# A change to a kernel

A Trainium2 kernel in raw Bass. Each change is traced through the code before it is run; then its result is given, and at the end why.

## The inputs

The reference program's inputs, by name, type and shape:

~~~text
x: float32 [8, 256, 128]
ctx_1024: float32 [8, 1601, 128]
itok_BxSx64_0_2047: int32 [8, 256, 64]
L0_xattn_Wq: float32 [128, 128]
L0_xattn_bq: float32 [128]
L0_xattn_Wkv: float32 [128, 256]
L0_xattn_bkv: float32 [256]
L0_xattn_Wo: float32 [128, 128]
L0_xattn_bo: float32 [128]
L0_ffn_w1: float32 [8, 352, 128]
L0_ffn_w2: float32 [8, 128, 352]
L0_ffn_w3: float32 [8, 352, 128]
L0_ffn_new_w1: float32 [1, 352, 128]
L0_ffn_new_w2: float32 [1, 128, 352]
L0_ffn_new_w3: float32 [1, 352, 128]
L0_ffn_gate_weight: float32 [8, 128]
L0_ffn_new_gate_weight: float32 [1, 128]
L0_ffn_gate_bias: float32 [1]
L1_xattn_W_q: float32 [128, 128]
L1_xattn_W_kv_down: float32 [128, 128]
L1_xattn_W_kv_up: float32 [256, 128]
L1_xattn_W_out: float32 [128, 128]
L1_ffn_gate_w: float32 [8, 128]
L1_ffn_w_gate: float32 [8, 128, 176]
L1_ffn_w_up: float32 [8, 128, 176]
L1_ffn_w_down: float32 [8, 176, 128]
L1_ffn_sw_gate: float32 [128, 176]
L1_ffn_sw_up: float32 [128, 176]
L1_ffn_sw_down: float32 [176, 128]
L1_ffn_shared_gate_w: float32 [1, 128]
~~~

## The kernel

This version passes the check below. Parts that the changes do not touch are left out, as marked.

~~~python
import numpy as np
import concourse.bass as bass
from concourse import mybir
from contextlib import ExitStack
P = 128
NB, NQ, D = 8, 256, 128
NS = NQ // P
NK = 1601
NK1 = 256
NIDX = 64
H, HD = 16, 8
NP = H // 2
SLOT = 64
KC = (NK + P - 1) // P
KLAST = NK - (KC - 1) * P
KC1 = NK1 // P
V1 = HD + 1
QPART = (0, 1, 2, 0, 1, 0)
KPART = (0, 0, 0, 1, 1, 2)
NT = len(QPART)
KROWS = NT * HD
MROWS = KROWS + 3
SCALE = float(HD) ** -0.5
EPS = 1e-5
NE = 9
I0, I1 = 352, 176
F0, F1 = NE * I0, NE * I1
NC0 = (F0 + P - 1) // P
J0 = 3
TAIL = I1 - P
NT1 = (NE + 1) // 2
NEG = -1e30
NPS = 6
NHID, NTH = 6, 2
QW, QG = 8, 4
QD = 32
TWO_ONES = float(np.array([1.0, 1.0], np.float32).view(np.uint16)[1::2].copy().view(np.float32)[0])
NM = 4
KM = (NK + NM - 1) // NM
MMAX = 512
def rows(c, total):
    return min(P, total - c * P)
def build(nc, x, ctx_in, itok, Wq, bq, Wkv, bkv, Wo, bo, w1, w2, w3, nw1, nw2, nw3, gw, ngw, gb,
          Wq1, Wd1, Wu1, Wout1, gw1, wg, wu, wd, swg, swu, swd, sgw, out):
    f32, bf16, i32, u32 = mybir.dt.float32, mybir.dt.bfloat16, mybir.dt.int32, mybir.dt.uint32
    ALU, ACT, AX = mybir.AluOpType, mybir.ActivationFunctionType, mybir.AxisListType.X
    k_parts = nc.dram_tensor("k_parts", [2, 3, P, NK], bf16, kind="Internal").ap()
    k1_parts = nc.dram_tensor("k1_parts", [3, P, NK1], bf16, kind="Internal").ap()
    with ExitStack() as es:
        def sb(name, shape, dt=f32):
            return es.enter_context(nc.sbuf_tensor(name, shape, dt))
        def psum(name, width):
            return es.enter_context(nc.psum_tensor(name, [P, width], f32))
# ... lines 54 to 90 left out
        ctx_sb, ctxT = sb("ctx_sb", [P, KC, D]), sb("ctxT", [P, NK])
        cT = sb("cT", [P, NK1])
        qs, qres = sb("qs", [P, NS, H, HD]), sb("qres", [P, NS, H, HD])
        qst = sb("qst", [P, NS, H, SLOT], bf16)
        qa = sb("qa", [P, NP, NS, P], bf16)
        mx = sb("mx", [P, 2, NS, 2, NM])
        mx1 = sb("mx1", [P, NP, 2, NS])
        nm, nmr = sb("nm", [P, 2, NS, 2]), sb("nmr", [P, NS, 2])
        probs = sb("probs", [P, NPS, 512])
        th, up, hid = sb("th", [P, NTH, NQ]), sb("up", [P, NTH, NQ]), sb("hid", [P, NHID, NQ])
        iota_i = hid[:, 0, 0:P].bitcast(i32)
        gT_nat = [hid[0:NE, 1 + k, 0:P] for k in range(2)]
        oT = sb("oT", [P, NQ])
        raw = sb("raw", [P, NS, H, V1])
        att, attT = sb("att", [P, NS, H, HD]), sb("attT", [P, NQ])
        rec = sb("rec", [P, NS, H])
        att1, rec1 = att, rec
        xqT = att[:, :, :, :].rearrange("p s h d -> p (s h d)")
        idx_i, idx_f = sb("idx_i", [P, NS, NIDX], i32), sb("idx_f", [P, NS, NIDX])
# ... lines 110 to 121 left out
        bs = [psum(f"b{k}", 512) for k in range(3)]
        ob = psum("ob", 512)
        quarter = [um[:, 512 * k:512 * (k + 1)] for k in range(4)]
        def sem(name):
            return es.enter_context(nc.semaphore(name))
        ctx_in_s, x_in, idx_in, k1st_in = (sem(n) for n in ("ctx_in", "x_in", "idx_in", "k1st_in"))
        kst_in = [sem(f"kst_in{c}") for c in range(NP // 2)]
        kw_done, out_stored = sem("kw_done"), sem("out_stored")
        mv_ready, rstd_ready, ln_ready = (sem(n) for n in ("mv_ready", "rstd_ready", "ln_ready"))
        xb_ready, acc_done, out_ready = (sem(n) for n in ("xb_ready", "acc_done", "out_ready"))
        f_psum, f_read, m_psum, u_read = (sem(n) for n in ("f_psum", "f_read", "m_psum", "u_read"))
        nm_ready, m_ready, pv_done, oT_ready, at_ready = (sem(n) for n in ("nm_ready", "m_ready", "pv_done", "oT_ready", "at_ready"))
        m1_ready, mulp, at1_ready = (sem(n) for n in ("m1_ready", "mulp", "at1_ready"))
        qres_ready, qst_ready, qres1_ready, qst1_ready = (sem(n) for n in ("qres_ready", "qst_ready", "qres1_ready", "qst1_ready"))
        idxf_ready, idxt_ready, idxc_ready, onehot_ready, onediff_ready, mask_ready = (
            sem(n) for n in ("idxf_ready", "idxt_ready", "idxc_ready", "onehot_ready", "onediff_ready", "mask_ready"))
        lz_ready, le_ready, rt_ready = sem("lz_ready"), sem("le_ready"), sem("rt_ready")
        gu_ready, th_ready, gt_done, hid_ready = (sem(n) for n in ("gu_ready", "th_ready", "gt_done", "hid_ready"))
        kf_ready, kp0_ready, kres_ready, kp1_ready, kp_ready = (sem(n) for n in ("kf_ready", "kp0_ready", "kres_ready", "kp1_ready", "kp_ready"))
# ... lines 141 to 144 left out
            def __init__(self, eng, s):
                self.eng, self.s, self.n = eng, s, 0
            def do(self, ins):
                self.n += 1
                ins.then_inc(self.s, 1)
            def wait(self):
                self.eng.wait_ge(self.s, self.n)
            def link(self, ins):
                self.do(ins)
                self.wait()
# ... lines 155 to 174 left out
        PARTS = NS * NM
        NH0 = NP * PARTS
        NG = (KC + 1) // 2
        NGB = NP * NG
        O_AT, C_AT = 1, 2
        NCNT = P // QW
        def chunks(j):
            return range(2 * j, min(2 * j + 2, KC))
        chunk0 = [(0, e, j) for e in range(NE) for j in range(J0)]
        chunk1 = []
# ... lines 185 to 188 left out
        CH = chunk0 + chunk1
        NCH = len(CH)
        def chunk_rows(u):
            l, e, j = CH[u]
            if l == 0:
                return min(P, I0 - j * P)
            return P if e < NE else (SLOT + TAIL if 2 * (e - NE) + 1 < NE else TAIL)
        def down_pieces(l, e):
            if l == 0:
                return [(chunk0.index((0, e, j)), 0, min(P, I0 - j * P), 2 * e + j if j < J0 - 1 else len(whole) + e) for j in range(J0)]
            o = SLOT * (e % 2)
            tail = NE + e // 2
            return [(len(chunk0) + chunk1.index((1, e, 0)), 0, P, e), (len(chunk0) + chunk1.index((1, tail, 0)), o, o + TAIL, tail)]
        F_NEED = {"s0": 2, "s1": 2, "ctx": 1, "key": 1, "val": 1, "lat": 1, "kv1": 1, "all0": 1, "q0": 1, "c0": 1, "cnt": 1,
                  "all1": 1, "q1": 1, "w1": 1, "c1": 1}
        M_NEED = {"part": 2, "pair1": 2, "xT4": 1, "pq0": 1, "mq": 1, "aT0": 1, "o0": 1, "xT1": 1, "gate0": 1, "xT2": 1, "pq1": 1,
                  "aT1": 1, "o1": 1, "xT3": 1, "gate1": 1, "dn": 1}
        SERIAL = ("key", "n4a", "n1a", "n2a", "n3a", "le0", "le1")
        def order():
            at = []
            def put(t, kind, b, n=0):
                at.append((t, len(at), kind, b, n))
            for b in range(NB):
                own, prep, chain = NGB * b, NGB * (b - 1), NGB * (b + 1)
                put(prep + 9, "ldx", b)
                put(prep + 9, "ldc", b)
                for n in range(4):
                    put(prep + 10 + 4.5 * n, "ctx", b, n)
                    put(prep + 12.4 + 4.5 * n, "key", b, n)
                    put(prep + 46.2 + 1.2 * n, "val", b, n)
                for c in range(NP // 2):
                    put(max(prep + 33, prep + 14 * c + 15), "rel", b, c)
                for d, kind in ((35.4, "n4"), (36.9, "n4a"), (37.9, "xT4"), (45.6, "pq0"), (50.6, "lat"), (51.0, "idx")):
                    put(prep + d, kind, b)
                for n in range(2):
                    put(prep + 49.6 + 0.6 * n, "all0", b, n)
                for k in range(NH0):
                    put(own - 5.2 + 0.42 * k if k < 12 else own + 0.82 * (k - 12) + 0.1, "part", b, k)
                for p in range(NP):
                    put(own + NG * p - (0.8 if p == 0 else 4.2), "q0", b, p)
                for g in range(NGB):
                    put(own + g, "s0", b, g)
                    put(own + g + 2.3, "w0", b, g)
                for p in range(NP):
                    put(own + NG * (p + 1) + O_AT + 0.4, "ev0", b, p)
                    put(own + NG * (p + 1) + C_AT + 0.2, "c0", b, p)
                for n in range(P // QG):
                    put(own + 1.5 * n + 0.6, "df", b, n)
                for n in range(NCNT):
                    put(own + 3 * n + 4.1, "eq", b, n)
                    put(own + 3 * n + 5.6, "cnt", b, n)
                put(own + 46.0, "key", b, 4)
                put(own + 49.7, "kv1", b)
                for d, kind in ((3.0, "nm0"), (3.6, "aT0"), (4.5, "o0"), (4.6, "n1"), (5.6, "n1a"), (6.2, "xT1"), (7.0, "gate0"), (8.0, "le0"), (8.6, "rt0"),
                                (10.0, "msk"), (12.0, "mq"), (28.0, "n2"), (28.9, "n2a"), (29.4, "xT2"), (30.1, "pq1")):
                    put(chain + d, kind, b)
                for u in range(len(chunk0)):
                    put(chain + 8.0 + u / 1.5, "gu", b, u)
                    put(chain + 8.8 + u / 1.5, "hd", b, u)
                for e in range(NE):
                    put(chain + 8.8 + (J0 * e + 2) / 1.5 + 0.5, "dn", b, e)
                for n in range(2):
                    put(chain + 32.4 + 0.7 * n, "all1", b, n)
                for p in range(NP):
                    for d, kind in ((0, "pair1"), (1.9, "q1"), (2.7, "s1"), (3.2, "mu"), (5.0, "w1"), (5.9, "c1")):
                        put(chain + 33.8 + 1.3 * p + d, kind, b, p)
                for d, kind in ((49.4, "nm1"), (50.3, "aT1"), (51.0, "o1"), (51.1, "n3"), (52.1, "n3a"), (52.7, "xT3"), (53.4, "gate1"), (54.2, "le1"), (54.8, "rt1")):
                    put(chain + d, kind, b)
                for v in range(len(chunk1)):
                    put(chain + 53.6 + v / 1.5, "gu", b, len(chunk0) + v)
                    put(chain + 54.4 + v / 1.5, "hd", b, len(chunk0) + v)
                for e in range(NE):
                    v = chunk1.index((1, e, 0))
                    put(chain + 54.4 + v / 1.5 + 0.5, "dn", b, NE + e)
                put(chain + 54.4 + (len(chunk1) - 1) / 1.5 + 0.6, "out", b)
            at.sort(key=lambda v: (v[0], v[1]))
            return [(kind, b, n) for _, _, kind, b, n in at]
        EV = order()
        fill, slot, rel, place, u_free, serial = {}, {}, {}, {}, {}, {}
        nfill = nslot = nrel = 0
        for ev in EV:
            kind, b, n = ev
            if kind in F_NEED:
                fill[ev] = nfill
# ... lines 273 to 283 left out
        for ev in EV:
# ... lines 285 to 296 left out
        def norm_no(kind, b):
            return count[kind + "a", b, 0]
        @block.sync
        def _(sp):
            def load_ctx(b):
                sp.dma_start(ctx_sb[:, 0:KC - 1, :],
                             ctx_in[b:b + 1, 0:(KC - 1) * P, :].rearrange("a (c p) d -> p (a c) d", p=P)).then_inc(ctx_in_s, 16)
                sp.dma_start(ctx_sb[0:KLAST, KC - 1, :],
                             ctx_in[b:b + 1, (KC - 1) * P:NK, :].rearrange("a k d -> (a k) d")).then_inc(ctx_in_s, 16)
            sp.dma_start(w1_nat[:, 0:22, :], w1.rearrange("e i d -> (e i) d").rearrange("(c p) d -> p c d", p=P)).then_inc(w_in, 16)
            sp.dma_start(w1_nat[:, 22:24, :], nw1[0, 0:256, :].rearrange("(c p) d -> p c d", p=P)).then_inc(w_in, 16)
            sp.dma_start(w1_nat[0:96, 24, :], nw1[0, 256:I0, :]).then_inc(w_in, 16)
# ... lines 309 to 344 left out
            for kind, b, n in EV:
# ... lines 346 to 393 left out
                elif kind == "out":
                    sp.wait_ge(out_ready, b + 1)
                    sp.dma_start(out[b:b + 1].rearrange("a (s p) d -> p (a s) d", p=P), xs[b % 3][:, :, :]).then_inc(out_stored, 16)
            sp.wait_ge(out_stored, 16 * NB)
        @block.tensor
        def _(pe):
            def keep_clock(n, bank=quarter[1]):
                for _ in range(n):
                    pe.matmul(bank, identb[:, :], identb[:, :].unsqueeze(1).to_broadcast([P, 4, P]), start=True, stop=True)
            def context_T(bank, g):
                for c in range(4 * g, min(4 * g + 4, KC)):
                    kn = rows(c, NK)
                    m = pe.transpose(bank[:, (c % 4) * P:(c % 4) * P + kn], ctx_sb[0:kn, c, :], ident[0:kn, 0:kn])
                return m
            def halves_T(bank, src):
                for s in range(NS):
                    m = pe.transpose(bank[:, s * P:(s + 1) * P], src(s), ident[:, :])
                return m
            def project(bank, src, w):
                for s in range(NS):
                    m = pe.matmul(bank[:, s * P:(s + 1) * P], src[:, s * P:(s + 1) * P], w, start=True, stop=True)
                return m
            def gate(bank, l):
                for s in range(NS):
                    m = pe.matmul(bank[:, s * NE:(s + 1) * NE], xnT[l][:, s * P:(s + 1) * P], gT[l][:, :], start=True, stop=True)
                return m
            def all_queries(bank, q, half):
                for k in range(8):
                    p, s = divmod(half * 8 + k, NS)
                    m = pe.transpose(bank[:, k * P:(k + 1) * P], q[:, s, 2 * p:2 * p + 2, :].rearrange("p h r -> p (h r)"), identb[:, :])
                return m
            def pair_queries(bank, q, p):
                for s in range(NS):
                    m = pe.transpose(bank[:, s * P:(s + 1) * P], q[:, s, 2 * p:2 * p + 2, :].rearrange("p h r -> p (h r)"), identb[:, :])
                return m
            def combine(bank, o):
                for s in range(NS):
                    m = pe.matmul(bank[:, s * 2 * V1:(s + 1) * 2 * V1], o[:, s * P:(s + 1) * P], comb[:, :], start=True, stop=True)
                return m
            def free_fill(e):
                if e >= 3:
                    pe.wait_ge(f_read, e - 2)
                return bs[e % 3][:, :]
            def free_slot(ev):
                if u_free[ev] > 0:
                    pe.wait_ge(u_read, u_free[ev])
                return quarter[place[ev][0]]
            def max_part(b, k):
# ... lines 442 to 445 left out
                if k % (4 * PARTS) == 0:
                    pe.wait_ge(f_read, fill["all0", b, p // 4] + 1)
                free_slot(("part", b, k))
                own = [quarter[q] for q in place["part", b, k]]
                n = min(KM, NK - j * KM)
                for hh in range(2):
                    o = SLOT * hh
                    m = pe.matmul(own[hh][:, 0:n], qa[o:o + SLOT, p, s, :], kst[o:o + SLOT, p, j * KM:j * KM + n], start=True, stop=True)
                m.then_inc(m_psum, 1)
            def scores(b, g):
                p, j = divmod(g, NG)
                e = fill["s0", b, g]
                if j == 0:
                    pe.wait_ge(f_read, fill["q0", b, p] + 1)
                own = [free_fill(e), free_fill(e + 1)]
                for c in chunks(j):
                    kn = rows(c, NK)
                    for hh in range(2):
                        o = SLOT * hh
                        m = pe.matmul(own[hh][0:kn, (c % 2) * NQ:(c % 2 + 1) * NQ], kst[o:o + SLOT, p, c * P:c * P + kn],
                                      qp[o:o + SLOT, p % 2, :], start=True, stop=True)
                        if c == chunks(j)[-1]:
                            m.then_inc(f_psum, 1)
            def weigh(b, g):
                p, j = divmod(g, NG)
# ... lines 471 to 481 left out
            def max_pair(b, p):
                free_slot(("pair1", b, p))
                own = [quarter[q] for q in place["pair1", b, p]]
                if p == 0:
                    pe.wait_ge(k1st_in, 16 * 2 * NT * (b + 1))
                    pe.wait_ge(u_read, rel["mq", b, 0] + 1)
                pe.wait_ge(f_read, fill["all1", b, p // 4] + 1)
                for hh in range(2):
                    pe.matmul(own[hh], identb[:, :], maskq[:, :, :].rearrange("p s k -> p (s k)"), start=True, stop=False)
                for s in range(NS):
                    for hh in range(2):
                        o = SLOT * hh
                        m = pe.matmul(own[hh][:, s * NK1:(s + 1) * NK1], qa1[o:o + SLOT, p, s, :], k1st[o:o + SLOT, p, :],
                                      start=False, stop=(s == NS - 1))
                m.then_inc(m_psum, 1)
            def scores1(b, p):
                e = fill["s1", b, p]
                pe.wait_ge(f_read, fill["q1", b, p] + 1)
                own = [free_fill(e), free_fill(e + 1)]
                for hh in range(2):
# ... lines 502 to 509 left out
            def weigh1(b, p):
                bank = free_fill(fill["w1", b, p])
                pe.wait_ge(mulp, 2 * (NP * b + p) + 2)
                for c in range(KC1):
                    for hh in range(2):
                        q = QD * (2 * hh + c)
                        v = c * H * V1 + (2 * p + hh) * V1
                        m = pe.matmul(bank[q:q + QD, 0:NQ], v1_all[:, v:v + QD], probs1[:, (2 * p + hh) % 4, c * NQ:(c + 1) * NQ],
                                      start=True, stop=True, tile_position=(0, q))
                m.then_inc(f_psum, 1)
            def gate_up(b, u):
                l, e, j = CH[u]
                n = chunk_rows(u)
                if l == 0 and u == 0:
                    pe.wait_ge(u_read, rel["xT1", b, 0] + 1)
                if u == len(chunk0):
                    pe.wait_ge(u_read, rel["xT3", b, 0] + 1)
                g = free_slot(("gu", b, u))
                if b == 0 and u == len(chunk0):
# ... lines 529 to 532 left out
            def down(b, e):
                l, own = divmod(e, NE)
                bank = free_slot(("dn", b, e))
                pieces = down_pieces(l, own)
                pe.wait_ge(hid_ready, NCH * b + max(u for u, _, _, _ in pieces) + 1)
                w = (w2T, wd_sb)[l]
                for s in range(NS):
                    for k, (u, r0, r1, at) in enumerate(pieces):
                        m = pe.matmul(bank[:, s * P:(s + 1) * P], hid[r0:r1, (NCH * b + u) % NHID, s * P:(s + 1) * P], w[r0:r1, at, :],
                                      start=(k == 0), stop=(k == len(pieces) - 1))
                m.then_inc(m_psum, 1)
# ... lines 544 to 560 left out
            for ev in EV:
# ... lines 562 to 643 left out
                elif kind in ("xT1", "xT2", "xT3"):
                    bank = free_slot(ev)
                    pe.wait_ge(ln_ready, norm_no("n" + kind[-1], b))
                    halves_T(bank, lambda s: xn[:, s, :]).then_inc(m_psum, 1)
                elif kind == "gate0":
                    bank = free_slot(ev)
                    pe.wait_ge(u_read, rel["xT1", b, 0] + 1)
                    gate(bank, 0).then_inc(m_psum, 1)
                elif kind == "pq1":
                    bank = free_slot(ev)
                    pe.wait_ge(u_read, rel["xT2", b, 0] + 1)
                    project(bank, xnT[0], wq1T[:, :]).then_inc(m_psum, 1)
                elif kind == "all1":
                    bank = free_fill(fill[ev])
# ... lines 658 to 669 left out
                elif kind == "c1":
                    bank = free_fill(fill[ev])
                    pe.wait_ge(f_read, fill["w1", b, n] + 1)
                    combine(bank, oT1).then_inc(f_psum, 1)
                elif kind == "aT1":
                    bank = free_slot(ev)
                    pe.wait_ge(at1_ready, b + 1)
                    halves_T(bank, lambda s: att1[:, s, :, :].rearrange("p h d -> p (h d)")).then_inc(m_psum, 1)
                elif kind == "o1":
                    bank = free_slot(ev)
                    pe.wait_ge(u_read, rel["aT1", b, 0] + 1)
                    project(bank, attT, wo1T[:, :]).then_inc(m_psum, 1)
                elif kind == "gate1":
                    bank = free_slot(ev)
                    pe.wait_ge(u_read, rel["xT3", b, 0] + 1)
                    gate(bank, 1).then_inc(m_psum, 1)
        @block.scalar
        def _(act):
            def copy(o, i):
                return act.activation(o, i, ACT.Copy)
            for g, (dst, srcs) in enumerate(stages):
                if g % 2 == 1:
                    act.wait_ge(stage_psum, g + 1)
                    np_, w = dst.shape
                    copy(dst, quarter[g % 4][0:np_, 0:w]).then_inc(stage_act, 1)
            act.wait_ge(stage_psum, len(stages))
            act.wait_ge(w2_in, 16 * 8)
            act.wait_ge(pre_dve, 9)
            for ev in EV:
                kind, b, n = ev
                if kind in F_NEED:
                    e = fill[ev]
                    bank = bs[e % 3][:, :]
                    act.wait_ge(f_psum, e + 1)
                if kind == "s0":
                    p, j = divmod(n, NG)
                    kn, w = rows(2 * j, NK), NQ * len(chunks(j))
                    own = NGB * b + n
                    if own >= 3:
                        act.wait_ge(pv_done, own - 2)
                    for hh in range(2):
                        act.wait_ge(f_psum, e + hh + 1)
                        act.activation(probs[0:kn, (2 * own + hh) % NPS, 0:w], bs[(e + hh) % 3][0:kn, 0:w], ACT.Exp).then_inc(f_read, 1)
                elif kind == "gu":
                    own, nr = NCH * b + n, chunk_rows(n)
                    act.wait_ge(gu_ready, own + 1)
                    if own >= NTH:
                        act.wait_ge(hid_ready, own - NTH + 1)
                    act.activation(th[0:nr, own % NTH, :], quarter[place[ev][0]][0:nr, 0:NQ], ACT.Tanh, scale=0.5).then_inc(th_ready, 1)
                    copy(up[0:nr, own % NTH, :], quarter[place[ev][0]][0:nr, NQ:2 * NQ]).then_inc(th_ready, 1)
                elif kind == "ev0":
                    act.wait_ge(pv_done, NGB * b + NG * (n + 1))
                    copy(oT[:, :], ob[:, 0:NQ]).then_inc(oT_ready, 1)
                elif kind == "ctx":
                    w = min(MMAX, NK - n * MMAX)
                    copy(ctxT[:, n * MMAX:n * MMAX + w], bank[:, 0:w]).then_inc(f_read, 1)
                elif kind == "key":
                    c = count[ev]
                    w = min(MMAX, NK - n * MMAX) if n < 4 else NK1
                    if c >= 2:
                        act.wait_ge(kp_ready, c - 1)
                        act.wait_ge(kw_done, 48 * (c - 1))
                    if n < 4:
                        act.activation(kf[:, 0:w], bank[:, 0:w], ACT.Identity, bias=bk_col[:, 0:1]).then_inc(kf_ready, 1)
                    else:
                        copy(kf[:, 0:w], bank[:, 0:w]).then_inc(kf_ready, 1)
                    act.wait_ge(kf_ready, c)
                    copy(kpart[0][:, 0:w], kf[:, 0:w]).then_inc(kp0_ready, 1)
                    act.wait_ge(kp0_ready, c).then_inc(f_read, 1)
                elif kind == "val":
                    nc_ = min(4, KC - 4 * n)
# ... lines 741 to 743 left out
                elif kind == "lat":
                    copy(cT[:, :], bank[:, 0:NK1]).then_inc(f_read, 1)
                elif kind == "kv1":
                    copy(v1aug[:, :, :, 0:HD], bank[:, 0:NK1].rearrange("p (c h d) -> p c h d", c=KC1, h=H)).then_inc(f_read, 1)
                elif kind == "all0":
                    copy(qa[:, 4 * n:4 * n + 4, :, :].rearrange("p a s q -> p (a s q)"), bank.bitcast(bf16)).then_inc(f_read, 1)
                elif kind == "all1":
                    copy(qa1[:, 4 * n:4 * n + 4, :, :].rearrange("p a s q -> p (a s q)"), bank.bitcast(bf16)).then_inc(f_read, 1)
                elif kind == "q0":
                    copy(qp[:, n % 2, :], bank.bitcast(bf16)[:, 0:NQ]).then_inc(f_read, 1)
                elif kind == "q1":
                    copy(qp1[:, n % 2, :], bank.bitcast(bf16)[:, 0:NQ]).then_inc(f_read, 1)
                elif kind == "s1":
                    if n >= 2:
                        act.wait_ge(f_psum, fill["w1", b, n - 2] + 1)
                    for hh in range(2):
                        act.wait_ge(f_psum, e + hh + 1)
                        act.activation(probs1[:, (2 * n + hh) % 4, :], bs[(e + hh) % 3][:, :], ACT.Exp).then_inc(f_read, 1)
                elif kind == "w1":
                    copy(oT1, bank[:, 0:NQ]).then_inc(f_read, 1)
                elif kind == "c0":
                    if n == 0 and b >= 1:
                        act.wait_ge(at_ready, b)
                    copy(raw[:, :, 2 * n:2 * n + 2, :].rearrange("p s h d -> p s (h d)"),
                         bank[:, 0:NS * 2 * V1].rearrange("p (s n) -> p s n", s=NS)).then_inc(f_read, 1)
                elif kind == "c1":
                    if n == 0 and b >= 1:
                        act.wait_ge(at1_ready, b)
                    copy(raw1[:, :, 2 * n:2 * n + 2, :].rearrange("p s h d -> p s (h d)"),
                         bank[:, 0:NS * 2 * V1].rearrange("p (s n) -> p s n", s=NS)).then_inc(f_read, 1)
# ... lines 774 to 778 left out
                elif kind in ("le0", "le1"):
                    act.wait_ge(lz_ready, count[ev])
                    act.activation(le[:, :, :], lz[:, :, :], ACT.Exp).then_inc(le_ready, 1)
        @block.vector
        def _(dve):
            def norm_stats(src, st):
                for s in range(NS):
                    st.do(dve.bn_stats(stats[:, s, :], src[:, s, :]))
                st.wait()
                for s in range(NS):
                    st.do(dve.bn_aggr(mv[:, s, :], stats[:, s, :]))
                st.wait()
                dve.tensor_scalar(veps[:, :, :], mv[:, :, 1:2], EPS, None, ALU.add).then_inc(mv_ready, 1)
            def norm_apply(n, src):
                dve.wait_ge(rstd_ready, n)
                for s in range(NS):
                    m = dve.tensor_scalar(xn[:, s, :], src[:, s, :], mv[:, s, 0:1], rstd[:, s, :], ALU.subtract, ALU.mult)
                m.then_inc(ln_ready, 1)
            def high_parts(q, st):
                st.link(dve.tensor_copy(q[:, :, :, 0:8], qs[:, :, :, :]))
                return dve.tensor_tensor(qres[:, :, :, :], qs[:, :, :, :], q[:, :, :, 0:8], ALU.subtract)
            def normalise(r, a, k, st):
                st.link(dve.reciprocal(k[:, :, :], r[:, :, :, HD]))
                return dve.tensor_tensor(a[:, :, :, :], r[:, :, :, 0:HD], k[:, :, :].unsqueeze(3).to_broadcast([P, NS, H, HD]), ALU.mult)
# ... lines 803 to 832 left out
            def queries0(bank, b, st):
                if b >= 1:
                    dve.wait_ge(f_psum, fill["q0", b - 1, NP - 1] + 1)
                    dve.wait_ge(qst_ready, b)
                st.do(dve.memset(qst[:, :, :, KROWS:MROWS], 0.0))
                dve.scalar_tensor_tensor(out=qs[:, :, :, :].rearrange("p s h d -> p s (h d)"),
                                         in0=bank[:, 0:NQ].rearrange("p (s n) -> p s n", s=NS), scalar=SCALE,
                                         in1=bqs[:, :].unsqueeze(1).to_broadcast([P, NS, D]), op0=ALU.mult, op1=ALU.add).then_inc(u_read, 1)
                dve.wait_ge(u_read, rel["pq0", b, 0] + 1)
                st.wait()
                high_parts(qst, st).then_inc(qres_ready, 1)
            def gate_scores1(bank, st):
                g = bank[:, 0:NS * NE].rearrange("p (s e) -> p s e", s=NS)
                st.link(dve.tensor_reduce(lneg[:, :], g[:, :, 0:8], AX, ALU.max, negate=True))
                st.link(dve.tensor_scalar(lz[:, :, 8:9], g[:, :, 8:9], -1.0, None, ALU.mult))
                dve.tensor_tensor(lz[:, :, 0:8], g[:, :, 0:8], lneg[:, :].unsqueeze(2).to_broadcast([P, NS, 8]), ALU.add).then_inc(u_read, 1)
# ... lines 849 to 858 left out
            for g, (dst, srcs) in enumerate(stages):
                if g % 2 == 0:
                    dve.wait_ge(stage_psum, g + 1)
                    np_, w = dst.shape
                    dve.tensor_copy(dst, quarter[g % 4][0:np_, 0:w]).then_inc(stage_dve, 1)
            dve.wait_ge(stage_psum, len(stages))
            dve.memset(kst[:, :, :].rearrange("p a k -> p (a k)").bitcast(f32), TWO_ONES).then_inc(kst_one, 1)
            dve.memset(k1st[:, :, :].rearrange("p a k -> p (a k)").bitcast(f32), TWO_ONES).then_inc(kst_one, 1)
            dve.wait_ge(w2_in, 16 * 8)
            dve.tensor_copy(xn[:, 0, :], bv_col[:, 0:1].to_broadcast([P, P])).then_inc(pre_bv, 1)
            st.do(dve.tensor_scalar(bqs[:, :], bqs[:, :], SCALE, None, ALU.mult))
            dve.wait_ge(pre_psum, 1)
            dve.tensor_tensor(bo_bc[:, :], quarter[1][:, 0:D], bo_bc[:, :], ALU.add).then_inc(pre_bo, 1)
            dve.wait_ge(pre_dve, 9)
            st.wait()
            accs = 0
            for ev in EV:
                kind, b, n = ev
                X = xs[b % 3]
                if kind in M_NEED:
                    bank = quarter[place[ev][0]]
                    pair = um[:, :].rearrange("p (h k) -> p h k", k=512)[:, place[ev][0]:place[ev][-1] + 1, :]
                    dve.wait_ge(m_psum, slot[ev] + 1)
                if kind == "part":
                    u, j = divmod(n, NM)
# ... lines 884 to 890 left out
                    if n % PARTS == PARTS - 1:
                        dve.wait_ge(u_read, rel[ev] + 1)
                        if own >= 2:
                            dve.wait_ge(m_ready, own - 1)
                        dve.tensor_reduce(nm[:, p % 2, :, :].rearrange("p s h -> p (s h)"), mx[:, p % 2, :, :, :].rearrange("p s h j -> p (s h) j"),
                                          AX, ALU.min).then_inc(nm_ready, 1)
                elif kind == "hd":
                    own, nr = NCH * b + n, chunk_rows(n)
                    g, t = quarter[place["gu", b, n][0]], th[0:nr, own % NTH, :]
                    dve.wait_ge(th_ready, 2 * own + 2)
                    dve.scalar_tensor_tensor(out=t, in0=t, scalar=1.0, in1=g[0:nr, 0:NQ], op0=ALU.add, op1=ALU.mult).then_inc(u_read, 1)
                elif kind == "dn":
                    l, e = divmod(n, NE)
                    dve.wait_ge(acc_done, accs) if accs else None
                    for s in range(NS):
                        m = dve.scalar_tensor_tensor(out=X[:, s, :], in0=bank[:, s * P:(s + 1) * P], scalar=cw[l][:, s, e:e + 1], in1=X[:, s, :],
                                                     op0=ALU.mult, op1=ALU.add)
                        if s == 0:
                            m.then_inc(acc_done, 1)
                        elif n == 2 * NE - 1:
                            m.then_inc(u_read, 1)
                            dve.wait_ge(u_read, rel[ev] + 1).then_inc(out_ready, 1)
                        else:
                            m.then_inc(u_read, 1)
                    accs += 1
                elif kind == "eq":
                    dve.wait_ge(onediff_ready, NCNT * b + n + 1)
                    own = onehot[:, n % 2, :, :].rearrange("p q r -> p (q r)")
                    dve.tensor_scalar(own, own, 0.0, None, ALU.is_equal).then_inc(onehot_ready, 1)
                elif kind == "n4":
                    dve.wait_ge(x_in, 16 * (b + 1))
                    norm_stats(X, st)
                elif kind in ("n1", "n3"):
                    dve.wait_ge(u_read, rel[{"n1": "o0", "n3": "o1"}[kind], b, 0] + 1)
                    norm_stats(X, st)
                elif kind == "n2":
                    dve.wait_ge(u_read, rel["dn", b, NE - 1] + 1)
                    norm_stats(X, st)
                elif kind in ("n4a", "n1a", "n2a", "n3a"):
# ... lines 930 to 940 left out
                elif kind == "nm1":
                    dve.wait_ge(f_read, fill["c1", b, NP - 1] + 1)
                    normalise(raw1, att1, rec1, st).then_inc(at1_ready, 1)
                elif kind in ("aT0", "aT1"):
                    dve.tensor_copy(attT[:, :], bank[:, 0:NQ]).then_inc(u_read, 1)
                elif kind in ("o0", "o1"):
                    if kind == "o0":
                        dve.wait_ge(xb_ready, b + 1)
                    dve.tensor_tensor(X[:, :, :], bank[:, 0:NQ].rearrange("p (s d) -> p s d", s=NS), X[:, :, :], ALU.add).then_inc(u_read, 1)
                elif kind in ("xT1", "xT2"):
# ... lines 951 to 953 left out
                elif kind == "gate0":
                    g = bank[:, 0:NS * NE].rearrange("p (s e) -> p s e", s=NS)
                    dve.tensor_tensor(ls[:, :, :], g, gb_bc[:, :].unsqueeze(1).to_broadcast([P, NS, NE]), ALU.add).then_inc(u_read, 1)
                    dve.wait_ge(u_read, rel[ev] + 1)
                    dve.tensor_scalar(lz[:, :, :], ls[:, :, :], -1.0, None, ALU.mult).then_inc(lz_ready, 1)
                elif kind == "gate1":
                    gate_scores1(bank, st)
                    dve.wait_ge(u_read, rel[ev] + 1).then_inc(lz_ready, 1)
                elif kind == "rt0":
                    routing(0, b, st)
                elif kind == "rt1":
                    routing(1, b, st)
                elif kind == "msk":
                    dve.wait_ge(f_read, fill["cnt", b, NCNT - 1] + 1)
                    if b >= 1:
                        dve.wait_ge(f_psum, fill["s1", b - 1, NP - 1] + 2)
                    dve.tensor_scalar(maskT[:, :, :], cntT[b % 2][:, :, :], 0.0, NEG, ALU.is_equal, ALU.mult).then_inc(mask_ready, 1)
                elif kind == "mq":
                    dve.tensor_copy(maskq[:, :, :].rearrange("p s k -> p (s k)"), bank.bitcast(bf16)[:, 0:NS * NK1]).then_inc(u_read, 1)
                elif kind == "pq1":
                    st.do(dve.memset(qst1[:, :, :, KROWS:SLOT], 0.0))
                    dve.tensor_scalar(qs[:, :, :, :], bank[:, 0:NQ].rearrange("p (s h d) -> p s h d", s=NS, h=H), SCALE, None,
                                      ALU.mult).then_inc(u_read, 1)
                    dve.wait_ge(u_read, rel[ev] + 1)
                    st.wait()
                    high_parts(qst1, st).then_inc(qres1_ready, 1)
                elif kind == "pair1":
                    dve.tensor_reduce(mx1[:, n, :, :], pair.rearrange("p h (s k) -> p h s k", k=NK1),
                                      AX, ALU.max, negate=True).then_inc(u_read, 1)
        @block.gpsimd
        def _(pool):
            def rstd_of(n):
                pool.wait_ge(mv_ready, n)
                pool.tensor_tensor(rstd[:, :, :], veps[:, :, :], neg_half[:, :, :], ALU.pow).then_inc(rstd_ready, 1)
# ... lines 988 to 1000 left out
            def low_parts(q, res_ready, ready, n, st):
                pool.wait_ge(res_ready, n)
                st.link(pool.tensor_copy(q[:, :, :, 8:16], qres[:, :, :, :]))
                st.link(pool.tensor_tensor(q[:, :, :, 16:24], qres[:, :, :, :], q[:, :, :, 8:16], ALU.subtract))
                st.link(pool.tensor_copy(q[:, :, :, 24:40], q[:, :, :, 0:16]))
                pool.tensor_copy(q[:, :, :, 40:48], q[:, :, :, 0:8]).then_inc(ready, 1)
            def max_parts(q, src, p, ready, n, st):
                def col(t):
                    return q[:, :, 2 * p:2 * p + 2, KROWS + t]
                st.link(pool.tensor_copy(col(0), src))
                st.link(pool.tensor_tensor(nmr[:, :, :], src, col(0), ALU.subtract))
                st.link(pool.tensor_copy(col(1), nmr[:, :, :]))
                pool.tensor_tensor(col(2), nmr[:, :, :], col(1), ALU.subtract).then_inc(ready, 1)
                pool.wait_ge(ready, n)
# ... lines 1015 to 1031 left out
            pool.wait_ge(pre_dve, 9)
            pool.wait_ge(stage_psum, len(stages))
            for ev in EV:
                kind, b, n = ev
                X = xs[b % 3]
                if kind == "part" and n % PARTS == PARTS - 1:
                    p = n // PARTS
                    pool.wait_ge(nm_ready, NP * b + p + 1)
                    max_parts(qst, nm[:, p % 2, :, :], p, m_ready, NP * b + p + 1, st)
                elif kind == "hd":
                    own, nr = NCH * b + n, chunk_rows(n)
                    pool.wait_ge(u_read, rel["gu", b, n] + 1)
                    if own >= NHID:
                        prev = own - NHID
                        pb, pu = divmod(prev, NCH)
                        pool.wait_ge(u_read, rel["dn", pb, max(e for e in range(2 * NE) if pu in [v[0] for v in down_pieces(*divmod(e, NE))])] + 1)
                    pool.tensor_tensor(hid[0:nr, own % NHID, :], th[0:nr, own % NTH, :], up[0:nr, own % NTH, :], ALU.mult).then_inc(hid_ready, 1)
                elif kind == "df":
                    own, q = divmod(QG * n, QW)
                    if q == 0 and NCNT * b + own >= 2:
                        prev = NCNT * b + own - 2
                        pool.wait_ge(f_psum, fill["cnt", prev // NCNT, prev % NCNT] + 1)
                    m = pool.tensor_tensor(onehot[:, own % 2, q:q + QG, :], iotab[:, :].unsqueeze(1).to_broadcast([P, QG, P]),
                                           idx_lo[:, QG * n:QG * (n + 1)].unsqueeze(2).to_broadcast([P, QG, P]), ALU.subtract)
                    if q + QG == QW:
                        m.then_inc(onediff_ready, 1)
# ... lines 1058 to 1062 left out
                elif kind == "xT4":
                    if b == 0:
                        pool.wait_ge(pre_bo, 1)
                    pool.wait_ge(ln_ready, norm_no("n4", b))
                    pool.tensor_tensor(X[:, :, :], X[:, :, :], bo_bc[:, :].unsqueeze(1).to_broadcast([P, NS, D]), ALU.add).then_inc(xb_ready, 1)
                elif kind == "idx":
                    next_indices(b, st)
# ... lines 1070 to 1082 left out
                elif kind == "pair1":
                    pool.wait_ge(u_read, rel[ev] + 1)
                    max_parts(qst1, mx1[:, n, :, :].rearrange("p h s -> p s h"), n, m1_ready, NP * b + n + 1, st)
                elif kind == "mu":
                    for hh in range(2):
                        own = probs1[:, (2 * n + hh) % 4, :]
                        pool.wait_ge(f_read, fill["s1", b, n] + hh + 1)
                        pool.tensor_tensor(own, own, cntT[b % 2][:, :, :].rearrange("p c q -> p (c q)"), ALU.mult).then_inc(mulp, 1)
_INS = ['x', 'ctx_1024', 'itok_BxSx64_0_2047', 'L0_xattn_Wq', 'L0_xattn_bq', 'L0_xattn_Wkv', 'L0_xattn_bkv', 'L0_xattn_Wo',
        'L0_xattn_bo', 'L0_ffn_w1', 'L0_ffn_w2', 'L0_ffn_w3', 'L0_ffn_new_w1', 'L0_ffn_new_w2', 'L0_ffn_new_w3',
# ... lines 1093 to 1095 left out
def kernel(**inputs):
# ... lines 1097 to 1101 left out
    for name in _INS:
        a = _np.ascontiguousarray(inputs[name])
        arrays[f"in_{name}"] = a
        args.append(nc.dram_tensor(f"in_{name}", a.shape, mybir.dt.from_np(a.dtype), kind="ExternalInput").ap())
    args.append(nc.dram_tensor("out_0", (NB, NQ, D), mybir.dt.float32, kind="ExternalOutput").ap())
# ... lines 1107 to 1110 left out
~~~

## The check

Each version is built for the chip and then run in the instruction-level simulator with its race detector on. The run must end, and the outputs must be finite and agree with the reference within bounds. A version can fail by a data race, a semaphore race, a deadlock, NaN or inf, wrong values, a read of memory that it has not written, or a refusal by the build. The simulator fills memory that was never written with NaN and refuses most reads of bytes that still belong to an earlier tile.

## Change 1, to the kernel above

~~~diff
--- before.py
+++ after.py
@@ -31,7 +31,7 @@
 NT1 = (NE + 1) // 2
 NEG = -1e30
 NPS = 6
-NHID, NTH = 6, 2
+NHID, NTH = 7, 3
 QW, QG = 8, 4
 QD = 32
 TWO_ONES = float(np.array([1.0, 1.0], np.float32).view(np.uint16)[1::2].copy().view(np.float32)[0])
@@ -97,7 +97,7 @@
         mx1 = sb("mx1", [P, NP, 2, NS])
         nm, nmr = sb("nm", [P, 2, NS, 2]), sb("nmr", [P, NS, 2])
         probs = sb("probs", [P, NPS, 512])
-        th, up, hid = sb("th", [P, NTH, NQ]), sb("up", [P, NTH, NQ]), sb("hid", [P, NHID, NQ])
+        th, hid = sb("th", [P, NTH, NQ]), sb("hid", [P, NHID, NQ])
         iota_i = hid[:, 0, 0:P].bitcast(i32)
         gT_nat = [hid[0:NE, 1 + k, 0:P] for k in range(2)]
         oT = sb("oT", [P, NQ])
@@ -199,31 +199,38 @@
             o = SLOT * (e % 2)
             tail = NE + e // 2
             return [(len(chunk0) + chunk1.index((1, e, 0)), 0, P, e), (len(chunk0) + chunk1.index((1, tail, 0)), o, o + TAIL, tail)]
+        def last_down(own):
+            b, u = divmod(own, NCH)
+            return "dn", b, max(e for e in range(2 * NE) if u in [piece[0] for piece in down_pieces(*divmod(e, NE))])
         F_NEED = {"s0": 2, "s1": 2, "ctx": 1, "key": 1, "val": 1, "lat": 1, "kv1": 1, "all0": 1, "q0": 1, "c0": 1, "cnt": 1,
                   "all1": 1, "q1": 1, "w1": 1, "c1": 1}
         M_NEED = {"part": 2, "pair1": 2, "xT4": 1, "pq0": 1, "mq": 1, "aT0": 1, "o0": 1, "xT1": 1, "gate0": 1, "xT2": 1, "pq1": 1,
                   "aT1": 1, "o1": 1, "xT3": 1, "gate1": 1, "dn": 1}
         SERIAL = ("key", "n4a", "n1a", "n2a", "n3a", "le0", "le1")
+        XL, CL = 56.0, 0.75
+        Y1 = XL - 1.0
+        Y0 = Y1 + CL * len(chunk1)
+        R = Y0 + CL * len(chunk0) + 1.6
         def order():
             at = []
             def put(t, kind, b, n=0):
                 at.append((t, len(at), kind, b, n))
             for b in range(NB):
-                own, prep, chain = NGB * b, NGB * (b - 1), NGB * (b + 1)
-                put(prep + 9, "ldx", b)
-                put(prep + 9, "ldc", b)
+                own, prep, chain = R * b, R * (b - 1), R * (b + 1)
+                put(prep + 2, "ldx", b)
+                put(prep + 2, "ldc", b)
                 for n in range(4):
-                    put(prep + 10 + 4.5 * n, "ctx", b, n)
-                    put(prep + 12.4 + 4.5 * n, "key", b, n)
-                    put(prep + 46.2 + 1.2 * n, "val", b, n)
+                    put(prep + 4.4 + 3 * n, "ctx", b, n)
+                    put(prep + 20.4 + 6 * n, "key", b, n)
+                    put(prep + Y0 + 2.2 + 2 * n, "val", b, n)
                 for c in range(NP // 2):
-                    put(max(prep + 33, prep + 14 * c + 15), "rel", b, c)
-                for d, kind in ((35.4, "n4"), (36.9, "n4a"), (37.9, "xT4"), (45.6, "pq0"), (50.6, "lat"), (51.0, "idx")):
-                    put(prep + d, kind, b)
+                    put(prep + (48 if c < 3 else XL + 1.5), "rel", b, c)
+                for d, kind in ((1.0, "n4"), (2.5, "n4a"), (3.3, "xT4"), (4.6, "idx"), (4.8, "pq0"), (12.1, "lat")):
+                    put(prep + Y0 + d, kind, b)
                 for n in range(2):
-                    put(prep + 49.6 + 0.6 * n, "all0", b, n)
+                    put(prep + Y0 + 9.1 + 0.6 * n, "all0", b, n)
                 for k in range(NH0):
-                    put(own - 5.2 + 0.42 * k if k < 12 else own + 0.82 * (k - 12) + 0.1, "part", b, k)
+                    put(own - 9.9 + 0.82 * k if k < 12 else own + 0.82 * (k - 12) + 0.1, "part", b, k)
                 for p in range(NP):
                     put(own + NG * p - (0.8 if p == 0 else 4.2), "q0", b, p)
                 for g in range(NGB):
@@ -237,30 +244,32 @@
                 for n in range(NCNT):
                     put(own + 3 * n + 4.1, "eq", b, n)
                     put(own + 3 * n + 5.6, "cnt", b, n)
-                put(own + 46.0, "key", b, 4)
-                put(own + 49.7, "kv1", b)
-                for d, kind in ((3.0, "nm0"), (3.6, "aT0"), (4.5, "o0"), (4.6, "n1"), (5.6, "n1a"), (6.2, "xT1"), (7.0, "gate0"), (8.0, "le0"), (8.6, "rt0"),
-                                (10.0, "msk"), (12.0, "mq"), (28.0, "n2"), (28.9, "n2a"), (29.4, "xT2"), (30.1, "pq1")):
+                put(own + 46.5, "key", b, 4)
+                put(own + 48.2, "kv1", b)
+                for d, kind in ((2.6, "nm0"), (3.2, "aT0"), (4.1, "o0"), (4.2, "n1"), (5.4, "n1a"), (6.1, "xT1"), (7.0, "gate0"), (8.1, "le0"), (8.7, "rt0"),
+                                (10.0, "msk"), (11.7, "mq")):
+                    put(own + XL + d, kind, b)
+                for u in range(len(chunk0)):
+                    put(own + Y0 + CL * u, "gu", b, u)
+                    put(own + Y0 + CL * u + 0.8, "hd", b, u)
+                for e in range(NE):
+                    put(own + Y0 + CL * (J0 * e + 2) + 2.2, "dn", b, e)
+                for d, kind in ((0.8, "n2"), (1.9, "n2a"), (2.4, "xT2"), (3.3, "pq1")):
                     put(chain + d, kind, b)
-                for u in range(len(chunk0)):
-                    put(chain + 8.0 + u / 1.5, "gu", b, u)
-                    put(chain + 8.8 + u / 1.5, "hd", b, u)
-                for e in range(NE):
-                    put(chain + 8.8 + (J0 * e + 2) / 1.5 + 0.5, "dn", b, e)
                 for n in range(2):
-                    put(chain + 32.4 + 0.7 * n, "all1", b, n)
+                    put(chain + 6.8 + 0.7 * n, "all1", b, n)
                 for p in range(NP):
-                    for d, kind in ((0, "pair1"), (1.9, "q1"), (2.7, "s1"), (3.2, "mu"), (5.0, "w1"), (5.9, "c1")):
-                        put(chain + 33.8 + 1.3 * p + d, kind, b, p)
-                for d, kind in ((49.4, "nm1"), (50.3, "aT1"), (51.0, "o1"), (51.1, "n3"), (52.1, "n3a"), (52.7, "xT3"), (53.4, "gate1"), (54.2, "le1"), (54.8, "rt1")):
+                    for d, kind in ((0, "pair1"), (2.05, "q1"), (3.05, "s1"), (3.6, "mu"), (6.05, "w1"), (7.05, "c1")):
+                        put(chain + 8.7 + 4.4 * p + d, kind, b, p)
+                for d, kind in ((47.4, "nm1"), (48.3, "aT1"), (49.2, "o1"), (49.3, "n3"), (50.7, "n3a"), (51.4, "xT3"), (52.3, "gate1"), (53.2, "le1"), (54.0, "rt1")):
                     put(chain + d, kind, b)
                 for v in range(len(chunk1)):
-                    put(chain + 53.6 + v / 1.5, "gu", b, len(chunk0) + v)
-                    put(chain + 54.4 + v / 1.5, "hd", b, len(chunk0) + v)
+                    put(chain + Y1 + CL * v, "gu", b, len(chunk0) + v)
+                    put(chain + Y1 + CL * v + 0.8, "hd", b, len(chunk0) + v)
                 for e in range(NE):
                     v = chunk1.index((1, e, 0))
-                    put(chain + 54.4 + v / 1.5 + 0.5, "dn", b, NE + e)
-                put(chain + 54.4 + (len(chunk1) - 1) / 1.5 + 0.6, "out", b)
+                    put(chain + Y1 + CL * v + 2.2, "dn", b, NE + e)
+                put(chain + Y1 + CL * (len(chunk1) - 1) + 2.3, "out", b)
             at.sort(key=lambda v: (v[0], v[1]))
             return [(kind, b, n) for _, _, kind, b, n in at]
         EV = order()
@@ -458,6 +467,8 @@
                 if j == 0:
                     pe.wait_ge(f_read, fill["q0", b, p] + 1)
                 own = [free_fill(e), free_fill(e + 1)]
+                if b == 0:
+                    keep_clock(1, own[0])
                 for c in chunks(j):
                     kn = rows(c, NK)
                     for hh in range(2):
@@ -716,7 +727,9 @@
                     if own >= NTH:
                         act.wait_ge(hid_ready, own - NTH + 1)
                     act.activation(th[0:nr, own % NTH, :], quarter[place[ev][0]][0:nr, 0:NQ], ACT.Tanh, scale=0.5).then_inc(th_ready, 1)
-                    copy(up[0:nr, own % NTH, :], quarter[place[ev][0]][0:nr, NQ:2 * NQ]).then_inc(th_ready, 1)
+                    if own >= NHID:
+                        act.wait_ge(m_psum, slot[last_down(own - NHID)] + 1)
+                    copy(hid[0:nr, own % NHID, :], quarter[place[ev][0]][0:nr, NQ:2 * NQ]).then_inc(th_ready, 1)
                 elif kind == "ev0":
                     act.wait_ge(pv_done, NGB * b + NG * (n + 1))
                     copy(oT[:, :], ob[:, 0:NQ]).then_inc(oT_ready, 1)
@@ -1041,11 +1054,7 @@
                 elif kind == "hd":
                     own, nr = NCH * b + n, chunk_rows(n)
                     pool.wait_ge(u_read, rel["gu", b, n] + 1)
-                    if own >= NHID:
-                        prev = own - NHID
-                        pb, pu = divmod(prev, NCH)
-                        pool.wait_ge(u_read, rel["dn", pb, max(e for e in range(2 * NE) if pu in [v[0] for v in down_pieces(*divmod(e, NE))])] + 1)
-                    pool.tensor_tensor(hid[0:nr, own % NHID, :], th[0:nr, own % NTH, :], up[0:nr, own % NTH, :], ALU.mult).then_inc(hid_ready, 1)
+                    pool.tensor_tensor(hid[0:nr, own % NHID, :], hid[0:nr, own % NHID, :], th[0:nr, own % NTH, :], ALU.mult).then_inc(hid_ready, 1)
                 elif kind == "df":
                     own, q = divmod(QG * n, QW)
                     if q == 0 and NCNT * b + own >= 2:
~~~

### Trace

1. Hunks in order.
 - Constants: `NHID, NTH = 7, 3`, which sets the depths of `hid` and `th`.
 - Allocation: `up` goes; `th` and `hid` remain.
 - New `last_down`, constants `XL, CL, Y1, Y0, R`, and new event times in `order()`. These reorder events on every engine and so `fill`, `slot`, `place` and `u_free`.
 - `scores`: one `keep_clock(1, own[0])` per group for b == 0, writing a `bs` bank.
 - Scalar `gu`: a new wait on `m_psum`, then a copy into `hid` instead of `up`.
 - Pool `hd`: the `u_read` wait on the old down is removed; the multiply is in place on `hid`.

2. Space and names. A slot of `[P, NQ]` f32 is 1024 bytes per partition. `th` grows by 1024, `hid` by 1024, and `up` gives back 2048, so the net is zero. `up` is used in the printed code only by the two lines rewritten here. `last_down` reads `NCH` and `down_pieces`, both defined above it. `slot` is filled before the engine blocks run.

3. Who writes `hid` before pool reads it? Scalar does `copy(hid[0:nr, own % NHID, :], ...).then_inc(th_ready, 1)`. Vector `hd` waits `th_ready, 2 * own + 2`, which covers both activations of that chunk, then increments `u_read`. Pool waits `u_read, rel["gu", b, n] + 1` and multiplies. The row count `nr` is the same on all three. The chain copy → vector → pool is complete, and the in-place operands have the same pattern. Both are f32 in SBUF, which pool may access.

4. What replaces the removed wait? Slot `own % 7` was last read by the down matmuls of chunk own-7. Scalar now waits `m_psum, slot[last_down(own - NHID)] + 1` before the copy. `down` attaches `m.then_inc(m_psum, 1)` to its last matmul, and the Trainium skill (TensorE page) says matmuls start and complete in program order, so all earlier reads of that down are finished. Vector waits on the same `slot[ev] + 1` convention. A layer-1 tail chunk serves two downs; `max(e ...)` picks the later. Pool's own write follows through step 3.

5. Is `th` safe with three slots? Scalar waits `hid_ready, own - NTH + 1` = own-2, hence pool finished chunk own-3, the last reader of `th[own % 3]`. For own = 3 that is `hid_ready >= 1`. Good.

6. Can the new scalar wait deadlock? In layer 0, chunk u issues at Y0 + 0.75u, and expert e's down at Y0 + 0.75(3e+2) + 2.2. For the worst chunk 3e the down is at 0.75·3e + 3.7, and `gu` of 3e+7 is at 0.75·3e + 5.25. The down is earlier in `EV`. Its `hd` of chunk 3e+2 is at 0.75·3e + 2.3, earlier still.
 - Layer 1: each expert needs its own chunk and a tail, giving 9 + 5 = 14 chunks (`chunk_rows` and `down_pieces` name them), so Y0 = 65.5 and R = 87.35. The lines filling `chunk1` are left out; with a tail just ahead of its pair the last down of a tail is again 3.7 after it, against 5.25.
 - Seam: layer 1 of batch b-1 runs 55 to 64.75 after R·b, and layer 0 of batch b starts at 65.5. Chunk numbers stay monotone, so `th_ready` and `hid_ready` counts follow issue order.
 Tensor work preceding such a down depends only on scalar events earlier in `EV`, so no cycle appears.

7. Start-up aliases: `iota_i` is `hid` slot 0 and `gT_nat` slots 1 and 2. Scalar is now the first later writer. It has passed `stage_psum >= len(stages)` and, for own 0, `gu_ready`, which stands behind `rel["xT1", 0, 0]`, hence `ln_ready`, hence `rstd_ready` from pool after its start-up. The early readers are behind that chain.

8. `keep_clock(1, own[0])`: both `free_fill` waits are issued while `own` is built, so the bank's former reader is done. The output is `[P, 512]` f32, exactly one bank; 512 moving columns are legal. It has no increment, so `f_psum` counts stand. The next writer of that bank is the hh = 0 matmul on rows 0:64 with `start=True`. Could it overlap the full-array matmul as a separate row tile? It shares rows 0:64 with it, and hh = 1 writes another bank; matmuls complete in order. Stale identity rows above `kn` are not read by `probs[0:kn, ...]`.

9. Reordered shared buffers, relative to R·b.
 - `att`/`xqT`: nm1(b-1) 47.4, aT1 48.3, nm0(b) 58.6, aT0 59.2, xT4(b+1) 68.8, pq0 70.3. Each vector write follows an `m_psum` wait on the previous reader.
 - `attT`: aT1 48.3, o1 49.2, aT0 59.2, o0 60.1. Disjoint.
 - `mv`/`xn`: n3 49.3/50.7, n1 60.2/61.4, n4 66.5/68.0, n2 88.15/89.25. No interleaving.
 - `xnT[0]`: layer-0 `gu` ends at 85, xT2 rewrites at 89.75.
 - `cw[0]` from rt0 64.7 is read until 87.2; `cw[1]` from 54.0 until 66.95. Routing's body is left out; its position is sound.

10. `qres` and `qs`: does pq1(b) at R(b+1)+3.3 overwrite `qres` while pool still forms low parts for pq0(b+1)? pq1 has no wait on `qst_ready`. Vector parts of batch b+1 begin at R(b+1)-9.9; their matmuls wait `f_read` for `all0`, which transposes the finished `qst`. Vector waits `m_psum` on them, so pool is past its `qres` reads. In the other direction pq0(b+1) follows every pair1(b-1), which needs `all1` of the finished `qst1`.

11. Keys, values and masks. `kst` reload at 48 follows scores for p ≤ 5 (ending at 41); the last at 57.5 follows group 55. `v1aug` at 48.2 follows w1 ending at 45.55. `val` from 67.7 follows the last weigh at 57.3. msk at 66 waits for s1(b-1), and mq at 67.7 follows pair1(b-1) ending at 39.5. w1 of pair p+1 (10.45) follows c1 of p (7.05), keeping `oT1` intact.

12. PSUM quarters: `gu` holds at most two at once (0.8 hold, 0.75 spacing). Part k = 1 falls at 78.27, between gu 17 (78.25) and hd 16 (78.3), and needs two neighbouring quarters. The former spacing of 1/1.5 with a 0.8 hold allowed a wider such window during parts, so the situation is not new; the allocator lines are left out and carry no verdict.

13. Weighing: no fault is established. The riskiest new access is scalar's copy into `hid`, closed by `act.wait_ge(m_psum, slot[last_down(own - NHID)] + 1)`, with the in-place pool multiply closed by `rel["gu", b, n] + 1`. Left-out allocator, load and wait lines leave some residual doubt. The forecast is that the version passes.

Verdict before the run: it passes the check (chance of passing: 80 in 100).

### Result

The version failed with a data race.

~~~text
RaceCondition: Single-core race (core 0)
READ(x1) without proper synchronization with prior op WRITE(x1) which is DVE instruction #2065, but this READ is only synchronized with DVE instructions through #2064.
Prior Instruction I-25004 : DVE TensorScalarPtr out=[dt.float32@x1_set+128:[[256, 128], [1, 128]]] in=[dt.float32@um_set+128:[[2048, 128], [1, 128]], dt.float32@cw1_set+9:[[18, 128], [1, 1]], dt.float32@x1_set+128:[[256, 128], [1, 128]]] op0=AluOpType.mult reverse0=False op1=AluOpType.add reverse1=False apply_transpose=False is_tensor_scalar_addr=False is_scalar_tensor_tensor=True is_tensor_tensor_scan=False negate_second_output=False  update:S[u_read]++1
Current Instruction I-25010 : DVE TensorScalarPtr out=[dt.float32@x1_set+128:[[256, 128], [1, 128]]] in=[dt.float32@um_set+640:[[2048, 128], [1, 128]], dt.float32@cw1_set+10:[[18, 128], [1, 1]], dt.float32@x1_set+128:[[256, 128], [1, 128]]] op0=AluOpType.mult reverse0=False op1=AluOpType.add reverse1=False apply_transpose=False is_tensor_scalar_addr=False is_scalar_tensor_tensor=True is_tensor_tensor_scan=False negate_second_output=False  update:S[u_read]++1
~~~

## Trying a fix

The message has DVE as both parties. I-25004 (#2065) writes `X[:, 1, :]` of `x1` with `cw1_set+9`, layer-1 expert 0; I-25010, expert 1 (`cw1_set+10`), reads it back, ordered only through #2064. `acc_done` is incremented only by the `s == 0` half; the `s == 1` half increments `u_read`, for which the next `dn` never waits. Formerly `dn` stood 1.3 after its `gu` and the next `hd` 1.47, so `hid_ready` carried the order. Now they stand at 2.2 and 0.75 + 0.8 = 1.55: that `hd` precedes `dn`. Elsewhere `nm0` and other linked work of the following batch likely fell between; batch 7, which also uses `xs[1]`, has none following. The repair must order both halves explicitly; a `u_read` wait in `dn` does so for every pair whatever the event times.

~~~diff
--- before.py
+++ after.py
@@ -916,4 +916,6 @@
                     l, e = divmod(n, NE)
                     dve.wait_ge(acc_done, accs) if accs else None
+                    if n % NE:
+                        dve.wait_ge(u_read, rel["dn", b, n - 1] + 1)
                     for s in range(NS):
                         m = dve.scalar_tensor_tensor(out=X[:, s, :], in0=bank[:, s * P:(s + 1) * P], scalar=cw[l][:, s, e:e + 1], in1=X[:, s, :],
~~~

The added wait counts the previous expert's `s == 1` increment, issued earlier by the same engine, so it cannot deadlock and later increments follow it. It covers both halves of `X`. The first expert of each layer follows routing and an `o0` or `o1` write that `norm_stats` already awaited. No memory or count changes. The reported pair lies late in the run, in a final batch, so few hidden faults should remain; left-out lines keep some doubt. Chance of passing: 84 in 100.

The patched version passed the check.

The run confirms that the added `u_read` wait ends the reported race; the patched version was not run on a chip. It cures the fault, but expert e's `s == 0` now also waits for the previous `s == 1`, which touches other columns, so that overlap is given up. The pair across layers gets no such wait and needs none: `n2` already waits for `rel["dn", b, NE - 1] + 1`, and `n3` for the `o1` write. That the chunks of experts 0 and 1 are neighbours, as the figure 1.55 takes them to be, "in a final batch" and the part given to `nm0` rest on the left-out `chunk1` order.

## Why change 1 failed

On VectorE a same-engine read-after-write needs a wait that covers the write, or an explicit drain; the checker requires it. Before the change the wait on `m_psum` gave it: `down` waits `hid_ready`, and pool's multiply waits for the `u_read` of an `hd` that followed the previous `dn`.

The Trainium skill's VectorE page says a same-engine read-after-write is not safe without a semaphore, but also that one intervening DVE op removed the staleness it measured. The next `dn`'s s = 0 intervenes, so likely only the checker objects.

The trace in hindsight. No step visited the `dn` branch of the vector block. Step 1 noted that the new times reorder events on every engine, but not which of vector's own waits relied on the old order. Step 6 worked out that down comes 2.2 after its chunk and `hd` 0.8 after, but used them only to test for deadlock. Step 9 listed buffers shared across reordered events and omitted `X`, which each `dn` both reads and writes. Step 13 called the copy into `hid` the riskiest new access, while the access that failed was the one to `X`.

The assumption was that vector accumulation into `X` was already ordered. Reading which half increments `acc_done`, then comparing 0.75 + 0.8 = 1.55 with 2.2, would have shown the gap between adjacent layer-1 chunks. Layer 0 keeps its cover: the previous `dn` falls 0.05 before the time of chunk 3e+2, whose `hd` is 0.8 after.

Step 12 partly closed its suspicion on the older spacing, which is no proof, though the results do not contradict it.

To carry over. When a reschedule moves an accumulating event past a neighbour's event, check each read-modify-write of the accumulator for a wait that covers the previous write of the part it reads, for every part. A wait reached only through other engines' counts can vanish when the order changes.
